# A change to a kernel

A Trainium2 kernel in raw Bass. Each change is traced through the code before it is run; then its result is given, and at the end why.

## The kernel

This version passes the check below. Parts that the changes do not touch are left out, as marked.

~~~python
from contextlib import ExitStack
import concourse.bass as bass
from concourse import mybir
P = 128
B = 4
S = 256
D = 256
T = B * S
TT = T // P
KT = D // P
QT = S // P
H0, K0 = 16, 128
E0 = H0 * K0
F = 1024
FT = F // P
# ... lines 16 to 24 left out
def wait(eng, sem, count):
    if isinstance(count, int) and count <= 0:
        return
    eng.wait_ge(sem, count)
class Core:
# ... lines 30 to 37 left out
        self.cols = self.sb("cols", [P, 2, P])
# ... lines 39 to 45 left out
    def load_projections(self, sp, layer, sem):
        ins, view = self.ins, "(t p) n -> p t n"
        if layer == 2:
            n = 64
            sp.dma_start(self.wq[:], ins["L2_xattn_Wq"].rearrange(view, p=P)).then_inc(sem, 16)
            sp.dma_start(self.wkv[:, :, 0:n], ins["L2_xattn_Wk"].rearrange(view, p=P)).then_inc(sem, 16)
            sp.dma_start(self.wkv[:, :, n:2 * n], ins["L2_xattn_Wv"].rearrange(view, p=P)).then_inc(sem, 16)
            sp.dma_start(self.bv_row[:, 0:n], ins["L2_xattn_bv"].rearrange("(o n) -> o n", o=1).broadcast_to([P, n])
                         ).then_inc(sem, 16)
            return 64
        sp.dma_start(self.wq[:], ins[f"L{layer}_xattn_q_w"].rearrange(view, p=P)).then_inc(sem, 16)
        sp.dma_start(self.wkv[:], ins[f"L{layer}_xattn_kv_w"].rearrange(view, p=P)).then_inc(sem, 16)
        sp.dma_start(self.bv_row[:], ins[f"L{layer}_xattn_kv_b"].rearrange("(o n) -> o n", o=1)
                     .broadcast_to([P, 2 * D])).then_inc(sem, 16)
# ... lines 60 to 63 left out
class Stage:
# ... lines 65 to 77 left out
    def psum(self, name, shape):
        return self.ctx.enter_context(self.core.nc.psum_tensor(f"{self.name}_{name}", shape, F32))
    def sem(self, name):
        self.sems.append(self.core.nc.alloc_semaphore(name=f"{self.name}_{name}"))
        return self.sems[-1]
    def slot_sems(self, name, count):
        return [self.sem(f"{name}{n}") for n in range(count)]
# ... lines 85 to 104 left out
def setup(core):
    nc, ins = core.nc, core.ins
    with core.stage("setup") as st:
        c_tok = st.sb("c_tok", [P, TT, D])
        rows = st.sb("rows", [P, 2, P])
# ... lines 110 to 113 left out
        ctx_in, rows_in, x_in = st.sem("ctx_in"), st.sem("rows_in"), st.sem("x_in")
        zeroed, ident_made, rows_zeroed = st.sem("zeroed"), st.sem("ident_made"), st.sem("rows_zeroed")
        cols_turned, ctx_turned, masked, mask_out = (
            st.sem("cols_turned"), st.sem("ctx_turned"), st.sem("masked"), st.sem("mask_out"))
        ctx_out, ctx_hi = st.sem("ctx_out"), st.sem("ctx_hi")
        with nc.Block() as block:
# ... lines 120 to 129 left out
            def _(act):
                act.wait_ge(rows_zeroed, 1)
                for name, (n, at, count) in PLACES.items():
# ... lines 133 to 136 left out
                    elif name == "L2_xattn_bk":
                        src = ins[name].rearrange("(c p) -> c p", c=1)
                        act.dma_start(rows[at:at + 1, n, 0:L2_BK], src).then_inc(rows_in, 16)
# ... lines 140 to 146 left out
            def _(pool):
                core.clear_used(pool)
                nc.gpsimd.memset(rows[:], 0.0).then_inc(rows_zeroed, 1)
# ... lines 150 to 188 left out
def turn(core, name, src, norm=None, eps=0.0, scale=None, offset=None, factor=1.0, ahead=None):
    nc, ident = core.nc, core.ident
    with core.stage(name) as st:
# ... lines 192 to 200 left out
        stats_done, mv_done, msq_done, base_done, power_set, rstd_done, normed_done, sc_done, tile_turned = [
            st.sem(n) for n in ("stats_done", "mv_done", "msq_done", "base_done", "power_set", "rstd_done",
                                "normed_done", "sc_done", "tile_turned")]
        z = type("Semaphores", (), {n: st.sem(n) for n in ("w_in0", "w_in1", "rows_in", "one_set", "split",
                                                           "hi_split", "chunk_out", "chunk_hi")})
        chunks = [(kt, slice(half * 512, (half + 1) * 512)) for half in range(2) for kt in range(KT)]
        with nc.Block() as block:
            if ahead is not None:
# ... lines 209 to 212 left out
                def _(act):
                    ahead.prepare_scalar(act, z)
                    act.wait_ge(sc_done, 1 if offset is None else 2)
                    for n, (kt, cols) in enumerate(chunks):
                        act.wait_ge(tile_turned, n + 1)
                        bias = 0.0 if offset is None else sc[:, KT + kt:KT + kt + 1]
                        nc.scalar.activation(core.xT[:, kt, cols], turned[:, n, :], ACT.Identity, bias=bias,
                                             scale=sc[:, kt:kt + 1]).then_inc(z.chunk_out, 1)
# ... lines 221 to 232 left out
            def _(dve):
                if scale is not None:
                    nc.vector.tensor_scalar(sc[:, 0:KT], scale, factor, None, ALU.mult).then_inc(sc_done, 1)
# ... lines 236 to 259 left out
                def trailing(n):
                    kt, cols = chunks[n]
# ... lines 262 to 264 left out
                for n, (kt, cols) in enumerate(chunks):
# ... lines 266 to 270 left out
                    nc.vector.tensor_copy(ahead.h_hi[:, kt, cols], core.xT[:, kt, cols]).then_inc(z.chunk_hi, 1)
# ... lines 272 to 286 left out
def steps(text):
    return [(w[0], int(w[1])) for w in text.split()]
# ... lines 289 to 294 left out
NK = S + 1
NKP = NK + 1
NPAIR = H0 // 2
PW = 2 * K0
class Turns:
# ... lines 300 to 316 left out
    def v_out(cls, p):
# ... lines 318 to 322 left out
class CrossBuffers:
# ... lines 324 to 334 left out
    def load_qk(self, sp, h, sem):
        for n, w in enumerate(("wq", "wk")):
            sp.dma_start(self.wqk_raw[:, n], self.input(w)[:, bass.ds(h * K0, K0)].rearrange("(t p) n -> p t n", p=P)
                         ).then_inc(sem, 16)
    def load_v(self, sp, p, sem):
        sp.dma_start(self.wv_raw[:], self.input("wv")[:, bass.ds(p * PW, PW)].rearrange("(t p) n -> p t n", p=P)
                     ).then_inc(sem, 16)
# ... lines 342 to 360 left out
    def prepare_pool(self, pool, z, part):
# ... lines 362 to 371 left out
        pool.wait_ge(z.split, part + 1)
        nc.gpsimd.tensor_tensor(lo, raw, hi.bitcast(F32), ALU.subtract)
def cross_attention0(core, i, w):
# ... lines 375 to 377 left out
    with core.stage(f"a{i}") as st:
# ... lines 379 to 381 left out
        q_hi, q_lo = st.sb("q_hi", [P, 2, T], F32R), st.sb("q_lo", [P, 2, T], F32R)
        k_hi, k_lo = st.sb("k_hi", [P, 2, B, NKP], F32R), st.sb("k_lo", [P, 2, B, NKP], F32R)
# ... lines 384 to 394 left out
        t_ps, o_ps = st.psum("t_ps", [P, 512]), st.psum("o_ps", [P, 512])
# ... lines 396 to 399 left out
        z = type("Semaphores", (), {n: st.sem(n) for n in sems})
# ... lines 401 to 412 left out
        with nc.Block() as block:
# ... lines 414 to 432 left out
            def _(pool):
                core.clear_used(pool)
                nc.gpsimd.memset(k_hi[:, :, :, NK:NKP].bitcast(F32), 0.0).then_inc(z.zero_set, 1)
                nc.gpsimd.memset(k_lo[:, :, :, NK:NKP].bitcast(F32), 0.0).then_inc(z.zero_set, 1)
# ... lines 437 to 448 left out
                def split_v(p):
                    pool.wait_ge(z.wv_in, 16 * p)
                    pool.wait_ge(z.turn_done, Turns.v_out(p - 1))
# ... lines 452 to 455 left out
                def split_o(p):
                    pool.wait_ge(z.wo_in, 16 * (p + 1))
                    if not (isinstance(p, int) and p == 0):
                        pool.wait_ge(z.turn_done, Turns.number_of_full(p - 1, 1, "Y", B - 1) + 1)
# ... lines 460 to 470 left out
                def key_bias(h, s):
                    wait(pool, z.s_done, B * (h - 1))
# ... lines 473 to 499 left out
            def _(act):
# ... lines 501 to 511 left out
                def step(kind, n, p, s, h):
                    u = B * h + n
                    if kind == "E":
                        act.wait_ge(z.max_done, u + 1)
                        wait(act, z.t_done, u - 1)
                        for qt in range(QT):
                            nc.scalar.activation(prob[:, n % 2, qt, 0:NK], s_ps[:, n % 2, qt, 0:NK], ACT.Exp,
                                                 bias=negmax[:, n % 2, qt:qt + 1],
                                                 accum_out=den[:, n % 2, qt:qt + 1]).then_inc(z.exp_done, 1)
                    elif kind == "G":
                        group(Turns.number(p, s, "G", n), Turns.bank(p, s, "G", n), h + 1, 1 - s, n)
                    elif kind == "C":
                        act.wait_ge(z.t_done, u + 1)
                        wait(act, z.v_done, u - 1)
                        nc.scalar.activation(pT_hi[:, n % 2], t_ps[:], ACT.Copy).then_inc(z.t_hi, 1)
                    elif kind == "H":
                        act.wait_ge(z.v_done, u + 1)
# ... lines 529 to 539 left out
            def _(dve):
# ... lines 541 to 544 left out
                def set_head(h, s):
                    wait(dve, z.o_lo, B * (h - 1))
                    nc.vector.tensor_scalar(hc[:, s], bias_cols[:, :, bass.ds(h, 1)].rearrange("p a o -> p (a o)"),
                                            1.0, None, ALU.mult).then_inc(z.head_set, 1)
                def set_pair(p):
                    if not (isinstance(p, int) and p == 0):
                        dve.wait_ge(z.turn_out, Turns.v_out(p - 1))
                    nc.vector.tensor_scalar(vb[:], w.vbias[:, bass.ds(p * PW, PW)], 1.0, None, ALU.mult
                                            ).then_inc(z.pair_set, 1)
                def group(number, bank, h, s, g):
                    dve.wait_ge(z.g_hi, 4 * h + g + 1)
                    ps = g_ps[:, bank]
                    if g < 2:
                        cols = slice(g * 512, (g + 1) * 512)
# ... lines 559 to 575 left out
                def step(kind, n, p, s, h, vs):
# ... lines 577 to 583 left out
                    elif kind == "N":
                        dve.wait_ge(z.exp_done, 2 * (u + 1))
# ... lines 586 to 600 left out
                    elif kind == "L":
                        dve.wait_ge(z.o_hi, u + 1)
                        cols = slice(n * S, (n + 1) * S)
# ... lines 604 to 636 left out
            def _(pe):
# ... lines 638 to 645 left out
                def group(number, bank, h, s, g):
# ... lines 647 to 649 left out
                    n, cols = g // 2, slice(g % 2 * 512, (g % 2 + 1) * 512)
# ... lines 651 to 664 left out
                def step(kind, n, p, s, h, vs):
# ... lines 666 to 668 left out
                    if kind == "S":
# ... lines 670 to 672 left out
                        wait(pe, z.exp_done, 2 * (u - 1))
                        for qt in range(QT):
                            cols = slice(n * S + qt * P, n * S + (qt + 1) * P)
# ... lines 676 to 691 left out
                    elif kind == "V":
# ... lines 693 to 700 left out
                        mm.then_inc(z.v_done, 1)
                    elif kind == "Y":
# ... lines 703 to 705 left out
                        for qt in range(QT):
                            cols = slice(n * S + qt * P, n * S + (qt + 1) * P)
# ... lines 708 to 722 left out
class MlpBuffers:
# ... lines 724 to 729 left out
        for half in range(2):
            src = self.core.ins[self.w1][:, half * (F // 2):(half + 1) * (F // 2)].rearrange("(t p) f -> p t f", p=P)
            sp.dma_start(self.w1_raw[:, half], src).then_inc((z.w_in0, z.w_in1)[half], 16)
    def prepare_scalar(self, act, z):
        for half in range(2):
            act.wait_ge((z.w_in0, z.w_in1)[half], 16)
            self.core.nc.scalar.activation(self.w1_hi[:, half], self.w1_raw[:, half], ACT.Copy).then_inc(z.hi_split, 1)
# ... lines 737 to 742 left out
def mlp(core, name, w, b1, w2, b2, gelu, next_layer=None, out=None):
    nc, ins = core.nc, core.ins
    with core.stage(name) as st:
# ... lines 746 to 750 left out
        w2_in, b2_in, w2_hi_done, w2_lo_done, h_done, h_out, hi_done, lo_done, y_done, y_out, x_ready, stored = [
            st.sem(n) for n in ("w2_in", "b2_in", "w2_hi_done", "w2_lo_done", "h_done", "h_out", "hi_done", "lo_done",
                                "y_done", "y_out", "x_ready", "stored")]
        next_in = st.sem("next_in")
# ... lines 755 to 757 left out
        with nc.Block() as block:
            @block.gpsimd
            def _(pool):
                core.clear_used(pool)
                for q in range(4):
                    part = slice(q * FT // 4, (q + 1) * FT // 4)
# ... lines 764 to 767 left out
            def _(sp):
# ... lines 769 to 772 left out
                if out is not None:
                    dst = out.rearrange("b (t p) d -> p (b t) d", p=P)
                    for t in range(0, TT, 2):
                        sp.wait_ge(y_out, t + 2)
                        sp.dma_start(dst[:, t:t + 2], core.x[:, t:t + 2]).then_inc(stored, 16)
                    sp.wait_ge(stored, 8 * TT)
            @block.tensor
            def _(pe):
# ... lines 781 to 785 left out
                for n in range(2 * FT):
# ... lines 787 to 790 left out
                    cols = slice(half * 512, (half + 1) * 512)
# ... lines 792 to 807 left out
            def _(act):
                for n in range(2 * FT):
# ... lines 810 to 814 left out
                    if 2 <= n < 6:
                        part = slice((n - 2) * FT // 4, (n - 1) * FT // 4)
                        act.wait_ge(w2_in, 16)
                        nc.scalar.activation(w2_hi[:, part], w2_raw[:, part], ACT.Copy).then_inc(w2_hi_done, 1)
# ... lines 819 to 844 left out
U = 4
class Small:
    def __init__(self, layer):
        self.layer, self.grouped = layer, layer == 2
        self.HD = 8 if self.grouped else 16
        self.NQ = 8 if self.grouped else 4
        self.quads = B * self.NQ
        self.kheads = 1 if self.grouped else 4
        self.NK = S if self.grouped else 2 * S
        self.NKT = self.NK // P
        self.W = 4 * self.HD
        self.VW = self.kheads * self.HD
        self.scale = self.HD ** -0.5 if self.grouped else 1.0 / self.HD
        self.MASK_ROW, self.MAX_ROW = 3 * self.HD, P - 1
def load_stacks(core, c, sp, q_stack, k_stack, q_st, k_st, i, s, q_in, k_in):
    HD = c.HD
    for n, part in enumerate((0, 0, 1)):
        sp.dma_start(q_st[n * HD:(n + 1) * HD, s].bitcast(F32),
                     q_stack[part, bass.ds(i * c.W, c.W), :].rearrange("(j d) t -> d j t", d=HD)).then_inc(q_in, 16)
    for n, part in enumerate((0, 1, 0)):
        sp.dma_start(k_st[n * HD:(n + 1) * HD, s].bitcast(F32),
                     k_stack[part, bass.ds(i * c.VW, c.VW), :].rearrange("(j d) t -> d j t", d=HD)).then_inc(k_in, 16)
    if not c.grouped:
        m = c.MASK_ROW
        sp.dma_start(k_st[m:m + 1, s].bitcast(F32),
                     core.maskrow[bass.ds(i // c.NQ, 1), :].rearrange("b (o t) -> b o t", o=1)
                     .broadcast_to([1, c.kheads, c.NK])).then_inc(k_in, 16)
def small_projections(core, c, q_stack, k_stack, v_all, q_st, k_st, v_st, mask):
    nc, ins, L = core.nc, core.ins, c.layer
    with core.stage(f"p{L}") as st:
# ... lines 875 to 878 left out
        KM = 1 if c.grouped else KT
        KP = 64 if c.grouped else P
        q_f, q_hi, q_lo = (st.sb("q_f", [P, KT, T]), st.sb("q_hi", [P, KT, T], F32R), st.sb("q_lo", [P, KT, T], F32R))
        k_f = st.sb("k_f", [KP, KM, B, n_k, S])
        k_hi, k_lo = st.sb("k_hi", [KP, KM, B, n_k, S], F32R), st.sb("k_lo", [KP, KM, B, n_k, S], F32R)
        qk_ps, v_ps = st.psum("qk_ps", [P, 4, 512]), st.psum("v_ps", [P, 4, 512])
        mask_in, qk_done, qk_f, qk_hi, qk_lo, v_done, v_out, stored = [
            st.sem(n) for n in ("mask_in", "qk_done", "qk_f", "qk_hi", "qk_lo", "v_done", "v_out",
                                "stored")]
        ones_set, stacks_zero, v_zero, rows_in, first_in = [
            st.sem(n) for n in ("ones_set", "stacks_zero", "v_zero", "rows_in", "first_in")]
# ... lines 890 to 900 left out
        groups = [(True, m, src, half) for m in range(KM) for src in range(n_k) for half in range(2)]
        groups += [(False, m, 0, half) for m in range(KT) for half in range(2)]
        tiles = [(src, t) for src in range(n_k) for t in range(TT)]
        def places(part_q, part_k, g):
            is_k, m, src, half = groups[g]
            if is_k:
                return part_k[:, m, 2 * half:2 * half + 2, src, :]
            return part_q[:, m, half * 512:(half + 1) * 512]
        def store(part, is_k, m):
            if is_k:
                return (k_stack[part].rearrange("(b c) t -> c b t", b=B)[m * KP:(m + 1) * KP],
                        (k_hi, k_lo)[part][:, m].rearrange("p b s t -> p b (s t)"))
            return (q_stack[part].rearrange("(b c) t -> c b t", b=B)[m * P:(m + 1) * P],
                    (q_hi, q_lo)[part][:, m].rearrange("p (b t) -> p b t", b=B))
        with nc.Block() as block:
            @block.gpsimd
            def _(pool):
                core.clear_used(pool)
                nc.gpsimd.memset(ones[:], 1.0).then_inc(ones_set, 1)
                nc.gpsimd.memset(v_st[:], 0.0).then_inc(v_zero, 1)
                nc.gpsimd.memset(q_st[:].bitcast(F32), 0.0).then_inc(stacks_zero, 1)
                nc.gpsimd.memset(k_st[:].bitcast(F32), 0.0).then_inc(stacks_zero, 1)
                pool.wait_ge(v_zero, 1)
                nc.gpsimd.memset(v_st[:, :, :, :, c.HD:c.HD + 1], 1.0)
            @block.sync
            def _(sp):
                if c.grouped:
                    sp.dma_start(mask[:], ins["mask_Bx1xSxS2_ff0"].rearrange("b o (t p) k -> p (b o t) k", p=P)
                                 ).then_inc(mask_in, 16)
                n = 0
                for g, (is_k, m, _, _) in enumerate(groups):
                    if g + 1 == len(groups) or groups[g + 1][:2] != (is_k, m):
                        for part in range(2):
                            sp.wait_ge((qk_hi, qk_lo)[part], g + 1)
                            dst, src = store(part, is_k, m)
                            sp.dma_start(dst, src.bitcast(F32)).then_inc(stored, 16)
# ... lines 937 to 940 left out
                if not c.grouped:
                    m = c.MASK_ROW
                    sp.dma_start(q_st[m:m + 1].bitcast(F32).rearrange("o u j t -> o (u j t)").rearrange(
                        "o (a n) -> o a n", n=512), row.broadcast_to([1, U * 2, 512])).then_inc(rows_in, 16)
                m = c.MAX_ROW
                sp.dma_start(k_st[m:m + 1].bitcast(F32).rearrange("o u j t -> o (u j t)").rearrange(
                    "o (a n) -> o a n", n=256), row[:, :, 0:256].broadcast_to([1, U * c.kheads * c.NK // 256, 256])
                    ).then_inc(rows_in, 16)
                sp.wait_ge(stored, 16 * n)
                sp.wait_ge(rows_in, 16 if c.grouped else 32)
                for i in range(2):
                    load_stacks(core, c, sp, q_stack, k_stack, q_st, k_st, i, i, first_in, first_in)
                if c.grouped:
                    sp.wait_ge(mask_in, 16)
                sp.wait_ge(first_in, 2 * 16 * (6 if c.grouped else 7))
            @block.tensor
            def _(pe):
                for g, (is_k, m, src, half) in enumerate(groups):
                    if g >= 4:
                        pe.wait_ge(qk_f, g - 3)
                    rhs = core.xT if not is_k or src else core.cT
                    for kt in range(KT):
                        lhs = k_cols(kt, m) if is_k else wq[:, kt, m * P:(m + 1) * P]
                        mm = nc.tensor.matmul(qk_ps[0:KP if is_k else P, g % 4], lhs,
                                              rhs[:, kt, half * 512:(half + 1) * 512],
                                              start=(kt == 0), stop=(kt == KT - 1))
                    mm.then_inc(qk_done, 1)
                for n, (src, t) in enumerate(tiles):
                    if n >= 4:
                        pe.wait_ge(v_out, n - 3)
                    lhs = (core.cT, core.xT)[src]
                    for kt in range(KT):
                        mm = nc.tensor.matmul(v_ps[:, n % 4, 0:KW], lhs[:, kt, t * P:(t + 1) * P], v_cols(kt),
                                              start=(kt == 0), stop=(kt == KT - 1))
                    mm.then_inc(v_done, 1)
            @block.vector
            def _(dve):
                for g, (is_k, m, src, half) in enumerate(groups):
                    dve.wait_ge(qk_done, g + 1)
                    ps, out = qk_ps[0:KP if is_k else P, g % 4], places(q_f, k_f, g)
                    if is_k:
                        nc.vector.tensor_scalar(out, ps.rearrange("p (b t) -> p b t", t=S), bk[0:KP, m:m + 1], None,
                                                ALU.add).then_inc(qk_f, 1)
                    else:
                        nc.vector.tensor_scalar(out, ps, bq[:, m:m + 1], c.scale, ALU.add, ALU.mult
                                                ).then_inc(qk_f, 1)
                    if g:
                        dve.wait_ge(qk_hi, g)
                        nc.vector.tensor_tensor(places(q_lo, k_lo, g - 1), places(q_f, k_f, g - 1),
                                                places(q_hi, k_hi, g - 1).bitcast(F32), ALU.subtract
                                                ).then_inc(qk_lo, 1)
                dve.wait_ge(qk_hi, len(groups))
                g = len(groups) - 1
                nc.vector.tensor_tensor(places(q_lo, k_lo, g), places(q_f, k_f, g),
                                        places(q_hi, k_hi, g).bitcast(F32), ALU.subtract).then_inc(qk_lo, 1)
                for n, (src, t) in enumerate(tiles):
                    dve.wait_ge(v_done, n + 1)
                    b, kt = t // QT, QT * src + t % QT
                    out = v_all[:, b * c.NQ:(b + 1) * c.NQ, kt, :]
                    nc.vector.tensor_tensor(out, v_ps[:, n % 4, 0:KW].rearrange("p (g w) -> p g w", w=c.VW),
                                            v_bias.rearrange("p (g w) -> p g w", w=c.VW), ALU.add).then_inc(v_out, 1)
            @block.scalar
            def _(act):
# ... lines 1004 to 1016 stand in the diff
        KW = 64
        wq, wkv, bv_row = core.wq, core.wkv, core.bv_row
        KP = KW
        q_f, q_hi, q_lo = (st.sb("q_f", [P, KT, T]), st.sb("q_hi", [P, KT, T], F32R), st.sb("q_lo", [P, KT, T], F32R))
# ... lines 1021 to 1030 stand in the diff
        v_bias = bv_row[:, 0:KW]
        groups = [(True, 0, half) for half in range(2)] + [(False, m, half) for m in range(KT) for half in range(2)]
        def places(part_q, part_k, g):
            is_k, m, half = groups[g]
            cols = slice(half * 512, (half + 1) * 512)
            return part_k[:, cols] if is_k else part_q[:, m, cols]
# ... lines 1037 to 1048 stand in the diff
                core.clear_used(pool)
                nc.gpsimd.memset(v_st[:], 0.0).then_inc(v_zero, 1)
                pool.wait_ge(v_zero, 1)
                nc.gpsimd.memset(v_st[:, :, :, c.HD:c.HD + 1], 1.0).then_inc(v_ones, 1)
            @block.sync
# ... lines 1054 to 1068 stand in the diff
                for g, (is_k, m, half) in enumerate(groups):
                    if g >= 4:
                        pe.wait_ge(qk_f, g - 3)
                    rhs = core.cT if is_k else core.xT
                    for kt in range(KT):
                        lhs = k_cols(kt) if is_k else wq[:, kt, m * P:(m + 1) * P]
                        mm = nc.tensor.matmul(qk_ps[0:KP if is_k else P, g % 4], lhs,
                                              rhs[:, kt, half * 512:(half + 1) * 512],
                                              start=(kt == 0), stop=(kt == KT - 1))
                    mm.then_inc(qk_done, 1)
                for t in range(TT):
                    if t >= 4:
                        pe.wait_ge(v_out, t - 3)
                    for kt in range(KT):
                        mm = nc.tensor.matmul(v_ps[:, t % 4, 0:KW], core.cT[:, kt, t * P:(t + 1) * P], v_cols(kt),
                                              start=(kt == 0), stop=(kt == KT - 1))
                    mm.then_inc(v_done, 1)
            @block.vector
            def _(dve):
                for g, (is_k, m, half) in enumerate(groups):
                    dve.wait_ge(qk_done, g + 1)
                    ps, out = qk_ps[0:KP if is_k else P, g % 4], places(q_f, k_f, g)
                    if is_k:
                        nc.vector.tensor_scalar(out, ps, bk[0:KP, m:m + 1], None, ALU.add).then_inc(qk_f, 1)
                    else:
                        nc.vector.tensor_scalar(out, ps, bq[:, m:m + 1], c.scale, ALU.add, ALU.mult
                                                ).then_inc(qk_f, 1)
                    if g:
                        dve.wait_ge(qk_hi, g)
                        nc.vector.tensor_tensor(places(q_lo, k_lo, g - 1), places(q_f, k_f, g - 1),
                                                places(q_hi, k_hi, g - 1).bitcast(F32), ALU.subtract
                                                ).then_inc(qk_lo, 1)
                dve.wait_ge(qk_hi, len(groups))
                g = len(groups) - 1
                nc.vector.tensor_tensor(places(q_lo, k_lo, g), places(q_f, k_f, g),
                                        places(q_hi, k_hi, g).bitcast(F32), ALU.subtract).then_inc(qk_lo, 1)
                dve.wait_ge(v_ones, 1)
                for t in range(TT):
                    dve.wait_ge(v_done, t + 1)
                    b, kt = t // QT, t % QT
                    nc.vector.tensor_tensor(v_st[:, b * c.NQ:(b + 1) * c.NQ, kt, 0:c.HD],
                                            v_ps[:, t % 4, 0:KW].rearrange("p (g w) -> p g w", w=c.HD),
                                            v_bias.rearrange("p (g w) -> p g w", w=c.HD), ALU.add).then_inc(v_out, 1)
            @block.scalar
            def _(act):
                for g in range(len(groups)):
                    act.wait_ge(qk_f, g + 1)
                    nc.scalar.activation(places(q_hi, k_hi, g), places(q_f, k_f, g), ACT.Copy).then_inc(qk_hi, 1)
# ... lines 1117 to 1123 stand in the diff
        for i in range(c.quads + 3):
            body(i, i if i < c.quads else None, i - 1 if 1 <= i <= c.quads else None, i - 2 if 2 <= i < c.quads + 2
                 else None)
    with core.stage(f"s{L}") as st:
        mx = st.sb("mx", [P, 2, NH, QT])
        masked = st.sb("masked", [P, 2, NH, QT, S])
        below = st.sb("below", [P, 2, NH, QT, S])
        probT = st.sb("probT", [P, 2, NH, NKT, S])
# ... lines 1132 to 1139 stand in the diff
        batch_in = st.slot_sems("batch_in", B)
# ... lines 1141 to 1150 stand in the diff
                for i in range(c.quads):
                    for h in range(NH):
                        u = NH * i + h
                        pool.wait_ge(z.max_done, QT * (u + 1))
                        wait(pool, z.t_done, u - 2 * NH + 1)
                        for qt in range(QT):
                            nc.gpsimd.tensor_scalar(below[:, i % 2, h, qt], masked[:, i % 2, h, qt], -1.0,
                                                    mx[:, i % 2, h, qt:qt + 1], ALU.mult, ALU.add
                                                    ).then_inc(z.below_done, 1)
            @block.scalar
            def _(act):
                def body(i, first, second, third):
                    for kind, n in act_steps:
                        if kind == "E" and second is not None:
# ... lines 1165 to 1176 stand in the diff
                def maxima(i, pair):
                    dve.wait_ge(z.s_done, 2 * i + pair + 1)
                    for h in range(2 * pair, 2 * pair + 2):
                        wait(dve, z.below_done, QT * (NH * (i - 2) + h + 1))
                        for qt in range(QT):
                            nc.vector.tensor_tensor_reduce(
                                out=masked[:, i % 2, h, qt], in0=s_ps[:, h, qt], in1=mask[:, i // NQ * QT + qt],
                                scale=1.0, scalar=-3.0e38, op0=ALU.add, op1=ALU.max,
                                accum_out=mx[:, i % 2, h, qt:qt + 1]).then_inc(z.max_done, 1)
# ... lines 1186 to 1192 stand in the diff
                        o_all[:, :, i].rearrange("p t (j d) -> p t j d", d=HD), xv[:, :, :, 0:HD],
                        rden[:].rearrange("p t (j o) -> p t j o", o=1).broadcast_to([P, QT, NH, HD]), ALU.mult
                        ).then_inc(z.x_out, 1)
                def body(i, first, second, third):
                    for kind, n in dve_steps:
                        if kind == "S" and first is not None:
                            maxima(first, n)
                        elif kind == "X" and third is not None:
                            outputs(third)
                rounds(body)
            @block.tensor
            def _(pe):
                def scores(i, pair):
# ... lines 1206 to 1211 stand in the diff
                            rows = slice(32 * h, 32 * h + 3 * HD)
                            mm = nc.tensor.matmul(s_ps[:, h, qt], q_st[rows, b, g, qt * P:(qt + 1) * P],
                                                  k_st[rows, b, g], start=True, stop=True)
                    mm.then_inc(z.s_done, 1)
# ... lines 1216 to 1233 stand in the diff
                def outputs(i):
                    pe.wait_ge(z.o_out, i + 1)
                    wait(pe, z.x_out, i)
                    for qt in range(QT):
                        mm = nc.tensor.transpose(x_ps[:, qt * P:(qt + 1) * P], oT[:, qt * P:(qt + 1) * P],
                                                 core.ident[:])
                    mm.then_inc(z.x_done, 1)
                def body(i, first, second, third):
                    for kind, n in pe_steps:
                        if kind == "S" and first is not None:
                            scores(first, n)
                        elif kind == "T" and second is not None:
                            turned(second, n)
                        elif kind == "P" and third is not None:
                            values(third, n)
                        elif kind == "X" and third is not None:
                            outputs(third)
                rounds(body)
def small_attention(core, c, q_stack, k_stack, v_all, o_all, q_st, k_st, v_st, mask):
    nc, L = core.nc, c.layer
    HD, NKT, KH = c.HD, c.NKT, c.kheads
    NM = 8
    NS = 4 if c.grouped else 8
    NE = 2 if c.grouped else 4
    LQ, LK = 3, 3 if c.grouped else 4
    if c.grouped:
        pe_steps, act_steps = steps("S0 E0 M0 S1 P0 S2 P1 S3 E1 X0"), steps("E0 O0 E1")
        dve_steps = steps("S0 M0 S1 S2 S3 X0")
    else:
        pe_steps = steps("S0 E0 S1 M0 P0 S2 P1 S3 E1 S4 P2 S5 E2 S6 P3 S7 E3 X0")
        act_steps, dve_steps = steps("E0 E1 E2 O0 E3"), steps("S0 S1 S2 M0 S3 S4 S5 S6 S7 X0")
    def turned(i):
        return not isinstance(i, int) or 1 <= i <= c.quads
    def iterations(body):
        def flags(i):
            return i < c.quads, 2 <= i <= c.quads + 1, i >= 3
        def run(eng):
            loops = (c.quads - 2 - U) // U
            for i in range(U):
                body(i // U, i, i % U, *flags(i), i + 2 < c.quads)
            with eng.Fori(1, 1 + loops) as r:
                for s in range(U):
                    body(r, U * r + s, s, True, True, True, True)
            for i in range(U * (1 + loops), c.quads + 3):
                body(i // U, i, i % U, *flags(i), i + 2 < c.quads)
        return run
    with core.stage(f"s{L}") as st:
        mx = st.sb("mx", [P, U, NM])
        mxT = st.sb("mxT", [NM, U, P], F32R)
        probT = st.sb("probT", [P, U, NE, 2 * 512])
        oT = st.sb("oT", [P, S])
        rden = st.sb("rden", [P, QT, 4])
        s_ps = st.psum("s_ps", [P, 2, 512])
        st_ps = st.psum("st_ps", [P, 4, 512])
        o_ps, x_ps = st.psum("o_ps", [P, 512]), st.psum("x_ps", [P, 512])
        names = ("v_in", "s_done", "max_done",
                 "mx_turned", "mx_out", "row_in", "st_done", "exp_done", "o_done", "o_out", "x_done", "rden_done",
                 "x_out", "mask_turned", "mask_hi", "mask_lo", "mask_set")
        z = type("Semaphores", (), {n: st.sem(n) for n in names})
        q_in, k_in = st.slot_sems("q_in", U), st.slot_sems("k_in", U)
        if c.grouped:
            mT_hi, mT_lo = st.sb("mT_hi", [P, B, NKT, S], F32R), st.sb("mT_lo", [P, B, NKT, S], F32R)
# ... lines 1296 to 1299 left out
        def prob_of(slot, j, kt):
            e, at = (kt, j * S) if c.grouped else (j, kt * S)
            return probT[:, slot, e, at:at + S]
        with nc.Block() as block:
            @block.sync
            def _(sp):
                def load(i, s):
                    wait(sp, z.st_done, NE * (i - 3))
                    load_stacks(core, c, sp, q_stack, k_stack, q_st, k_st, i, s, q_in[s], k_in[s])
                def body(r, i, s, st1, st2, st3, ahead):
                    if turned(i):
                        sp.wait_ge(z.mx_out, i)
                        m, s1 = c.MAX_ROW, (s + 3) % U
                        sp.dma_start(q_st[m:m + 1, s1].bitcast(F32).rearrange("o j (t n) -> o (j t) n", n=P),
# ... lines 1314 to 1318 left out
            def _(pool):
                core.clear_used(pool)
                def body(r, i, s, st1, st2, st3, ahead):
                    if st1:
                        if c.grouped:
                            wait(pool, z.max_done, NM * (i - 3))
                            nc.gpsimd.tensor_copy(mask_st[:, s], mask[:, bass.ds((i // c.NQ) * QT, QT)]
                                                  ).then_inc(z.mask_set, 1)
                        wait(pool, z.o_done, i - 3)
                        src = v_all[:, bass.ds(i, 1)].rearrange("p o k (j d) -> p (o k) j d", d=HD)
                        nc.gpsimd.tensor_copy(v_st[:, s, :, :, 0:HD], src).then_inc(z.v_in, 1)
                iterations(body)(pool)
            @block.scalar
            def _(act):
                if c.grouped:
                    for b in range(B):
                        act.wait_ge(z.mask_turned, b + 1)
                        nc.scalar.activation(mT_hi[:, b].rearrange("p k t -> p (k t)"), st_ps[:, b], ACT.Copy
                                             ).then_inc(z.mask_hi, 1)
                def step(kind, n, i, s, st1, st2, st3):
                    if kind == "O" and st3:
                        act.wait_ge(z.o_done, i - 2)
                        wait(act, z.x_done, i - 3)
                        nc.scalar.activation(oT[:], o_ps[:, 0:S], ACT.Copy).then_inc(z.o_out, 1)
                    elif kind == "E" and st2:
                        act.wait_ge(z.st_done, NE * (i - 2) + n + 1)
                        nc.scalar.activation(probT[:, (s + 2) % U, n],
                                             st_ps[:, 2 * (n % 2):2 * (n % 2) + 2].rearrange("p k t -> p (k t)"),
                                             ACT.Exp).then_inc(z.exp_done, 1)
# ... lines 1348 to 1352 left out
            def _(dve):
                if c.grouped:
                    nc.vector.tensor_copy(ident_r[:], core.ident[:]).then_inc(z.mask_lo, 1)
                    for b in range(B):
                        dve.wait_ge(z.mask_hi, b + 1)
                        nc.vector.tensor_tensor(mT_lo[:, b].rearrange("p k t -> p (k t)"), st_ps[:, b],
                                                mT_hi[:, b].bitcast(F32).rearrange("p k t -> p (k t)"), ALU.subtract
                                                ).then_inc(z.mask_lo, 1)
                def maxima(n, i, s):
# ... lines 1362 to 1368 left out
                    qt, pair = n % 2, n // 2
# ... lines 1370 to 1372 left out
                    for jj in range(2):
                        m = QT * (2 * pair + jj) + qt
                        nc.vector.tensor_tensor_reduce(
                            out=masked[:, n % 2, jj], in0=s_ps[:, n % 2, jj * S:(jj + 1) * S],
                            in1=mask_st[:, s, qt],
                            scale=1.0, scalar=-3.0e38, op0=ALU.add, op1=ALU.max,
                            accum_out=mx[:, s, m:m + 1]).then_inc(z.max_done, 1)
                def outputs(i):
                    dve.wait_ge(z.x_done, i - 2)
                    wait(dve, z.x_out, i - 3)
                    xv = x_ps[:, 0:S].rearrange("p (t j w) -> p t j w", t=QT, j=4)
                    nc.vector.reciprocal(rden[:], xv[:, :, :, HD]).then_inc(z.rden_done, 1)
                    dve.wait_ge(z.rden_done, i - 2)
                    nc.vector.tensor_tensor(
                        o_all[:, :, bass.ds(i - 3, 1)].rearrange("p t g (j d) -> p t (g j) d", d=HD),
                        xv[:, :, :, 0:HD], rden[:].rearrange("p t (j o) -> p t j o", o=1)
                        .broadcast_to([P, QT, 4, HD]), ALU.mult).then_inc(z.x_out, 1)
                def body(r, i, s, st1, st2, st3, ahead):
                    if st1:
                        wait(dve, z.mx_turned, i - 3)
                    for kind, n in dve_steps:
# ... lines 1394 to 1397 left out
                        if kind == "M" and turned(i):
                            dve.wait_ge(z.mx_turned, i)
                            wait(dve, z.row_in, 16 * (i - 3))
                            nc.vector.tensor_scalar(mxT[:, (s + 3) % U], x_ps[0:NM, S:S + P], -1.0, None, ALU.mult
# ... lines 1402 to 1404 left out
            def _(pe):
                if c.grouped:
                    for b in range(B):
                        for kt in range(NKT):
                            for qt in range(QT):
                                at = kt * S + qt * P
                                mm = nc.tensor.transpose(st_ps[:, b, at:at + P],
                                                         mask[:, b * QT + qt, kt * P:(kt + 1) * P], core.ident[:])
                        mm.then_inc(z.mask_turned, 1)
                    pe.wait_ge(z.mask_lo, B + 1)
                def scores(n, i, s, r):
# ... lines 1416 to 1421 left out
                    if c.grouped:
                        qt, pair = n % 2, n // 2
                        for jj in range(2):
                            mm = nc.tensor.matmul(s_ps[:, n % 2, jj * S:(jj + 1) * S],
                                                  q_st[0:m, s, 2 * pair + jj, qt * P:(qt + 1) * P], k_st[0:m, s, 0],
# ... lines 1427 to 1432 left out
                def shifted(n, i, s):
                    if n == 0:
                        pe.wait_ge(z.row_in, 16 * (i - 1))
                    wait(pe, z.exp_done, NE * (i - 2) + n - 1)
# ... lines 1437 to 1452 left out
                def values(kt, i, s):
                    if kt == 0:
                        pe.wait_ge(z.exp_done, NE * (i - 2))
                        pe.wait_ge(z.v_in, i - 2)
                        wait(pe, z.o_out, i - 3)
# ... lines 1458 to 1462 left out
                def body(r, i, s, st1, st2, st3, ahead):
                    for kind, n in pe_steps:
# ... lines 1465 to 1470 left out
                        elif kind == "X" and st3:
                            pe.wait_ge(z.o_out, i - 2)
                            wait(pe, z.mx_out, min(i, c.quads) if isinstance(i, int) else i)
                            wait(pe, z.x_out, i - 3)
# ... lines 1475 to 1478 left out
                        elif kind == "M" and turned(i):
                            pe.wait_ge(z.max_done, NM * i)
                            wait(pe, z.x_out, i - 3)
# ... lines 1482 to 1485 left out
def project_out(core, name, c, o_all, wo, bo, dst):
    nc, ins = core.nc, core.ins
    with core.stage(name) as st:
        w_sb, b_row = st.sb("w", [P, KT, D]), st.sb("b_row", [P, D])
        t_ps, y_ps = st.psum("t_ps", [P, 4, 512]), st.psum("y_ps", [P, 4, 512])
        w_in, b_in, turned, t_out, x_ready, y_done, y_out = [
            st.sem(n) for n in ("w_in", "b_in", "turned", "t_out", "x_ready", "y_done", "y_out")]
# ... lines 1493 to 1534 left out
def final_norm(core, name, gamma, beta, next_layer):
    nc, ins = core.nc, core.ins
    with core.stage(name) as st:
# ... lines 1538 to 1540 left out
        rows_in, stats_done, mv_done, base_done, power_set, rstd_done, x_norm, x_scaled = [
            st.sem(n) for n in ("rows_in", "stats_done", "mv_done", "base_done", "power_set", "rstd_done", "x_norm",
                                "x_scaled")]
        next_in = st.sem("next_in")
# ... lines 1545 to 1578 left out
def small_layer(core, layer, wo, bo, out=None):
# ... lines 1580 to 1586 left out
    q_stack = nc.dram_tensor(f"q_stack{layer}", q_shape, F32).ap()
    k_stack = nc.dram_tensor(f"k_stack{layer}", k_shape, F32).ap()
    with core.stage(f"a{layer}", holds_others=True) as outer:
        a_tok = core.x if c.grouped else outer.sb("a_tok", [P, TT, D])
        with core.stage(f"l{layer}", holds_others=True) as st:
            o_all = st.sb("o_all", [P, QT, c.quads, c.W])
            if c.grouped:
                q_st, k_st = (st.sb(n, [P, B, c.NQ, S], F32R) for n in ("q_st", "k_st"))
                v_st = st.sb("v_st", [P, c.quads, c.NKT, 32])
# ... lines 1596 to 1598 left out
            else:
                v_all = st.sb("v_all", [P, c.quads, c.NKT, c.VW])
                q_st = st.sb("q_st", [P, U, 4, S], F32R)
                k_st = st.sb("k_st", [P, U, c.kheads, c.NK], F32R)
                v_st = st.sb("v_st", [P, U, c.NKT, c.kheads, 32])
# ... lines 1604 to 1608 left out
        else:
            name = f"L{layer}_xattn_%s"
            norm_and_mlp(core, layer, a_tok, name % "mlp_w1", name % "mlp_b1", name % "mlp_w2", name % "mlp_b2",
                         ACT.Gelu_apprx_tanh, 2 if layer == 1 else None, out, norm="rms", eps=EPS,
                         scale=columns(core, name % "postnorm_w"))
# ... lines 1614 to 1645 left out
~~~

## The check

Each version is built for the chip and then run in the instruction-level simulator with its race detector on. The run must end, and the outputs must be finite and agree with the reference within bounds. A version can fail by a data race, a semaphore race, a deadlock, NaN or inf, wrong values, a read of memory that it has not written, or a refusal by the build. The simulator fills memory that was never written with NaN and refuses most reads of bytes that still belong to an earlier tile.

## Change 1, to the kernel above

~~~diff
--- before.py
+++ after.py
@@ -1004,13 +1004,14 @@
                 for g in range(len(groups)):
                     act.wait_ge(qk_f, g + 1)
                     nc.scalar.activation(places(q_hi, k_hi, g), places(q_f, k_f, g), ACT.Copy).then_inc(qk_hi, 1)
-def load_wide(c, sp, q_stack, k_stack, q_st, k_st, b, sem):
+def load_keys(c, sp, k_stack, k_st, b, sem):
     for j in range(4):
-        rows, cols = slice(32 * j, 32 * j + 3 * c.HD), slice(b * S, (b + 1) * S)
-        sp.dma_start(k_st[rows, b].bitcast(F32), k_stack[:, :, :, cols].rearrange("g n d t -> (n d) g t")
-                     ).then_inc(sem, 16)
-        sp.dma_start(q_st[rows, b].bitcast(F32), q_stack[:, j, :, :, cols].rearrange("g n d t -> (n d) g t")
-                     ).then_inc(sem, 16)
+        sp.dma_start(k_st[32 * j:32 * j + 3 * c.HD, b].bitcast(F32),
+                     k_stack[:, :, :, b * S:(b + 1) * S].rearrange("g n d t -> (n d) g t")).then_inc(sem, 16)
+def load_queries(c, sp, q_stack, q_st, b, gs, sem):
+    for j in range(4):
+        sp.dma_start(q_st[32 * j:32 * j + 3 * c.HD, b, gs].bitcast(F32),
+                     q_stack[gs, j, :, :, b * S:(b + 1) * S].rearrange("g n d t -> (n d) g t")).then_inc(sem, 16)
 def wide_projections(core, c, q_stack, k_stack, q_st, k_st, v_st, mask):
     nc, ins, L = core.nc, core.ins, c.layer
     with core.stage(f"p{L}") as st:
@@ -1021,10 +1022,10 @@
         k_f = st.sb("k_f", [KP, T])
         k_hi, k_lo = st.sb("k_hi", [KP, T], F32R), st.sb("k_lo", [KP, T], F32R)
         qk_ps, v_ps = st.psum("qk_ps", [P, 4, 512]), st.psum("v_ps", [P, 4, 512])
-        mask_in, qk_done, qk_f, qk_hi, qk_lo, v_done, v_out, stored = [
-            st.sem(n) for n in ("mask_in", "qk_done", "qk_f", "qk_hi", "qk_lo", "v_done", "v_out",
-                                "stored")]
+        mask_in, qk_done, qk_f, qk_hi, qk_lo, v_done, v_out = [
+            st.sem(n) for n in ("mask_in", "qk_done", "qk_f", "qk_hi", "qk_lo", "v_done", "v_out")]
         v_zero, v_ones, first_in = [st.sem(n) for n in ("v_zero", "v_ones", "first_in")]
+        k_stored, q_stored = st.sem("k_stored"), st.slot_sems("q_stored", KT)
         bq, bk = columns(core, f"L{L}_xattn_bq"), columns(core, f"L{L}_xattn_bk")
         k_cols = lambda kt: wkv[:, kt, 0:KW]
         v_cols = lambda kt: wkv[:, kt, KW:2 * KW]
@@ -1037,12 +1038,11 @@
         def store(sp, part, is_k, m):
             if is_k:
                 for n in ((0, 2), (1,))[part]:
-                    sp.dma_start(k_stack[:, n], (k_hi, k_lo)[part][:].bitcast(F32)).then_inc(stored, 16)
-                return 2 - part
+                    sp.dma_start(k_stack[:, n], (k_hi, k_lo)[part][:].bitcast(F32)).then_inc(k_stored, 16)
+                return
             heads = q_stack.rearrange("g j n d t -> (g j) n d t")[P // c.HD * m:P // c.HD * (m + 1)]
             for n in ((0, 1), (2,))[part]:
-                sp.dma_start(heads[:, n], (q_hi, q_lo)[part][:, m].bitcast(F32)).then_inc(stored, 16)
-            return 2 - part
+                sp.dma_start(heads[:, n], (q_hi, q_lo)[part][:, m].bitcast(F32)).then_inc(q_stored[m], 16)
         with nc.Block() as block:
             @block.gpsimd
             def _(pool):
@@ -1054,15 +1054,20 @@
             def _(sp):
                 sp.dma_start(mask[:], ins["mask_Bx1xSxS2_ff0"].rearrange("b o (t p) k -> p (b o t) k", p=P)
                              ).then_inc(mask_in, 16)
-                n = 0
-                for g, (is_k, m, half) in enumerate(groups):
-                    if half == 1:
-                        for part in range(2):
-                            sp.wait_ge((qk_hi, qk_lo)[part], g + 1)
-                            n += store(sp, part, is_k, m)
-                sp.wait_ge(stored, 16 * n)
-                load_wide(c, sp, q_stack, k_stack, q_st, k_st, 0, first_in)
+                def stores(g):
+                    is_k, m, _ = groups[g]
+                    for part in range(2):
+                        sp.wait_ge((qk_hi, qk_lo)[part], g + 1)
+                        store(sp, part, is_k, m)
+                stores(1)
+                stores(3)
+                sp.wait_ge(k_stored, 16 * 3)
+                load_keys(c, sp, k_stack, k_st, 0, first_in)
+                stores(5)
+                sp.wait_ge(q_stored[0], 16 * 3)
+                load_queries(c, sp, q_stack, q_st, 0, slice(0, c.NQ // 2), first_in)
                 sp.wait_ge(mask_in, 16)
+                sp.wait_ge(q_stored[1], 16 * 3)
                 sp.wait_ge(first_in, 16 * 8)
             @block.tensor
             def _(pe):
@@ -1117,7 +1122,7 @@
 def wide_attention(core, c, q_stack, k_stack, o_all, q_st, k_st, v_st, mask):
     nc, L = core.nc, c.layer
     HD, NQ, NKT, NH = c.HD, c.NQ, c.NKT, 4
-    pe_steps = steps("S0 T0 P0 T1 S1 T2 P1 T3 X0")
+    pe_steps = steps("S0 S1 T0 T1 P0 P1 T2 T3 X0")
     act_steps = steps("E0 E1 O0 E2 E3")
     dve_steps = steps("S0 S1 X0")
     def rounds(body):
@@ -1132,8 +1137,9 @@
         oT = st.sb("oT", [P, S])
         rden = st.sb("rden", [P, QT, NH])
         s_ps = st.psum("s_ps", [P, NH, QT, S])
-        st_ps = st.psum("st_ps", [P, 2, NKT, S])
-        o_ps, x_ps = st.psum("o_ps", [P, 512]), st.psum("x_ps", [P, 512])
+        st_ps = st.psum("st_ps", [P, 3, NKT, S])
+        ox_ps = st.psum("ox_ps", [P, 2, S])
+        o_ps, x_ps = ox_ps[:, 0], ox_ps[:, 1]
         names = ("s_done", "max_done", "below_done", "t_done", "exp_done", "o_done", "o_out", "x_done", "rden_done",
                  "x_out")
         z = type("Semaphores", (), {n: st.sem(n) for n in names})
@@ -1141,10 +1147,10 @@
         with nc.Block() as block:
             @block.sync
             def _(sp):
+                load_queries(c, sp, q_stack, q_st, 0, slice(NQ // 2, NQ), batch_in[0])
                 for b in range(1, B):
-                    load_wide(c, sp, q_stack, k_stack, q_st, k_st, b, batch_in[b])
-                for b in range(1, B):
-                    sp.wait_ge(batch_in[b], 16 * 8)
+                    load_keys(c, sp, k_stack, k_st, b, batch_in[b])
+                    load_queries(c, sp, q_stack, q_st, b, slice(0, NQ), batch_in[b])
             @block.gpsimd
             def _(pool):
                 core.clear_used(pool)
@@ -1165,12 +1171,12 @@
                             u = NH * second + n
                             act.wait_ge(z.t_done, u + 1)
                             wait(act, z.o_done, second - 1)
-                            nc.scalar.activation(probT[:, second % 2, n], st_ps[:, u % 2], ACT.Exp, scale=-1.0
+                            nc.scalar.activation(probT[:, second % 2, n], st_ps[:, u % 3], ACT.Exp, scale=-1.0
                                                  ).then_inc(z.exp_done, 1)
                         elif kind == "O" and third is not None:
                             act.wait_ge(z.o_done, third + 1)
                             wait(act, z.x_done, third)
-                            nc.scalar.activation(oT[:], o_ps[:, 0:S], ACT.Copy).then_inc(z.o_out, 1)
+                            nc.scalar.activation(oT[:], o_ps, ACT.Copy).then_inc(z.o_out, 1)
                 rounds(body)
             @block.vector
             def _(dve):
@@ -1186,7 +1192,7 @@
                 def outputs(i):
                     dve.wait_ge(z.x_done, i + 1)
                     wait(dve, z.x_out, i)
-                    xv = x_ps[:, 0:S].rearrange("p (t j w) -> p t j w", t=QT, j=NH)
+                    xv = x_ps.rearrange("p (t j w) -> p t j w", t=QT, j=NH)
                     nc.vector.reciprocal(rden[:], xv[:, :, :, HD]).then_inc(z.rden_done, 1)
                     dve.wait_ge(z.rden_done, i + 1)
                     nc.vector.tensor_tensor(
@@ -1206,6 +1212,8 @@
                     b, g = i // NQ, i % NQ
                     if b and g == 0 and pair == 0:
                         pe.wait_ge(batch_in[b], 16 * 8)
+                    if b == 0 and g == NQ // 2 and pair == 0:
+                        pe.wait_ge(batch_in[0], 16 * 4)
                     wait(pe, z.max_done, QT * (NH * (i - 1) + 2 * pair + 2))
                     for qt in range(QT):
                         for h in range(2 * pair, 2 * pair + 2):
@@ -1216,18 +1224,18 @@
                 def turned(i, h):
                     u = NH * i + h
                     pe.wait_ge(z.below_done, QT * (u + 1))
-                    wait(pe, z.exp_done, u - 1)
+                    wait(pe, z.exp_done, u - 2)
                     for kt in range(NKT):
                         for qt in range(QT):
-                            mm = nc.tensor.transpose(st_ps[:, u % 2, kt, qt * P:(qt + 1) * P],
+                            mm = nc.tensor.transpose(st_ps[:, u % 3, kt, qt * P:(qt + 1) * P],
                                                      below[:, i % 2, h, qt, kt * P:(kt + 1) * P], core.ident[:])
                     mm.then_inc(z.t_done, 1)
                 def values(i, kt):
                     if kt == 0:
                         pe.wait_ge(z.exp_done, NH * (i + 1))
-                        wait(pe, z.o_out, i)
+                        wait(pe, z.x_out, i)
                     for h in range(NH):
-                        mm = nc.tensor.matmul(o_ps[32 * h:32 * h + 32, 0:S], v_st[:, i, kt], probT[:, i % 2, h, kt],
+                        mm = nc.tensor.matmul(ox_ps[32 * h:32 * h + 32, 0], v_st[:, i, kt], probT[:, i % 2, h, kt],
                                               start=(kt == 0), stop=(kt == NKT - 1))
                     if kt == NKT - 1:
                         mm.then_inc(z.o_done, 1)
~~~

### Trace

1. The diff in order.
 - `load_wide` splits into `load_keys` and `load_queries`; the latter takes a quad range `gs`.
 - `stored` is replaced by `k_stored` and `q_stored[0..1]`; `store` increments these.
 - The SP block of `wide_projections` becomes `stores(1)`, `stores(3)`, key load, `stores(5)`, half query load, waits.
 - `pe_steps` is reordered to `S0 S1 T0 T1 P0 P1 T2 T3 X0`.
 - `st_ps` grows from 2 to 3 slots; `o_ps` and `x_ps` become halves of `ox_ps`.
 - The SP block of `wide_attention` loads quads 4..7 of batch 0 on `batch_in[0]`; its final waits go.
 - `u % 2` becomes `u % 3` in ACT and PE; the exp wait becomes `u - 2`.
 - PE gains a wait on `batch_in[0]`; `values` waits `x_out` instead of `o_out`.

2. Store counts. `groups` is K half 0, K half 1, Q m=0 halves 0 and 1, Q m=1 halves 0 and 1, so indices 1, 3, 5 are the closing halves. `stores(1)` waits `qk_hi` and `qk_lo` at 2, issuing two DMAs for part 0 and one for part 1: `k_stored` ends at 48, the value waited for. `stores(3)` waits 4 and gives `q_stored[0]` 48; `stores(5)` waits 6 and gives `q_stored[1]` 48. Every wait on `k_stored` or `q_stored` asks for the total of its semaphore, so no partial completion can meet it. All nine stores are awaited before the stage ends, so `q_hi`, `q_lo`, `k_hi` and `k_lo` are not freed under a live DMA.

3. Could the early loads read DRAM before it is written? `load_keys` follows the `k_stored` wait. `load_queries(..., slice(0, 4))` follows `q_stored[0]`. With HD = 8, `P // c.HD` is 16 heads per m; heads are `(g j)` with four j, so m=0 holds g 0..3 exactly. `stores(5)` may still be writing heads 16..31, which are g 4..7, disjoint in DRAM. The later load of g 4..7 follows the stage in which SP waited `q_stored[1]` at 48. Ordered.

4. `first_in`: four key DMAs plus four query DMAs give 128, the wait `16 * 8`. SBUF rows are 32j to 32j+23 as before, and `scores` reads `slice(32 * h, 32 * h + 3 * HD)`, the same 24 rows. Destination shape [24, 4, 256] matches the source `(n d) g t` = [24, 4, 256]; merging n and d uses the same strides as the old code, since only g is sliced.

5. Second half of batch 0: `batch_in[0]` receives 4 increments of 16. PE waits 64 at b = 0, g = 4, pair 0, before any matmul on quad 4. Quads 0..3 use the part already awaited. While PE reads q_st[..., 0, 0:4], SP writes q_st[..., 0, 4:8]: separate bytes. For i = 8, 16, 24 PE waits `batch_in[b]` at 128, which is four keys plus four queries. Do the removed SP waits leave anything unfinished at the end? PE meets all four totals, so every load has landed before PE finishes.

6. PSUM space: `s_ps` 4*2*256*4 = 8 KiB, 4 banks; `st_ps` 3*2*256*4 = 6 KiB, 3 banks; `ox_ps` 2 KiB, 1 bank. That is 8 banks, exactly the 16 KiB the Trainium skill's PSUM page gives. Each `st_ps` slot is one whole bank.

7. Three slots. `turned` for u writes slot u % 3, last held by u-3. `exp_done` at u-2 means exps 0..u-3 are complete. u = 2 skips the wait; u = 3 waits 1 (exp 0 has read slot 0); u = 127 waits 125 (exp 124, slot 1 = 127 % 3). ACT reads `u % 3` after `t_done` u+1. Same slot on both sides, and PE and ACT never meet in one bank.

8. Shared bank `ox_ps`: can two engines be in it together? Take quad i. `values(i, 0)` waits `x_out` at i, so DVE has finished `outputs(i-1)`. That DVE step waited `x_done` i, and PE issued that transpose only after `o_out` i, so ACT's copy of quad i-1 is finished too; the removed `o_out` wait is implied. ACT reads `o_ps` after `o_done` i+1. PE's `outputs(i)` waits `o_out` i+1 before writing the other half. DVE reads after `x_done` i+1, and its `x_out` increment is on the last reader, with the reciprocal awaited through `rden_done`. The accesses form one chain, so there is no collision.

9. Could `start` flags in the shared bank wipe a partial sum? The PSUM page says `first_mm` clears bits over bank × written quadrants. `values` kt=0 clears quadrant h for each h separately; kt=1 adds in the same quadrant. P0 and P1 are adjacent in `pe_steps`, with nothing between in that bank. The X transposes come after the whole group and its copy, clearing only bits; the data of the o half is no longer needed. At the next quad, kt=0 starts anew, after `x_out` has protected the x half.

10. Deadlock, with new PE order. Round i:
 - S0, S1 for quad i need `max_done` of quad i-1, from the prior DVE round.
 - T0, T1 for quad i-1 need exps E1, E2 of quad i-2. ACT's round i-1 has O0(i-3) before E2; it needs P1(i-3), issued in PE round i-1.
 - P0 needs E3(i-2) and `x_out` i-2, that is DVE's X(i-3), whose PE transpose ended round i-1. DVE precedes it by maxima(i-1), needing scores of round i-1 and below(i-3); Pool needs maxima(i-3) and T of quad i-5 for that.
 - T2 needs E3(i-2). T3 needs E0(i-1), whose T0 was issued this round and whose `o_done` wait is i-2, met by values(i-3).
 - X0(i-2) needs O0(i-2), after E0 and E1 of this round, both with transposes already issued.
 Round 1: T3 has u = 3, waits `exp_done` 1, and E0(0) waits only `t_done` 1. The last rounds drop S and then T, removing waits. No cycle.

11. Other buffers under the order: `probT[second % 2]` is rewritten after `o_done` second-1, so values(second-2) has read it. `below` is rewritten after `t_done` u-7, so T of u-8 is done. `oT` is rewritten after `x_done` third. These do not depend on step order.

12. Operands: `o_ps` is a [128, 256] view into `oT[:]` of [P, 256]; `x_ps` splits as 2*4*32 = 256; the matmul output `ox_ps[32h:32h+32, 0]` is [32, 256] for v_st 32 columns and 256 moving columns, starting on a quadrant. Only TensorE, ACT and DVE touch it. Any other caller of `load_wide` in omitted lines cannot be seen; both printed calls were replaced.

13. The riskiest new access is the `values` write into the bank shared with `x_ps`; it is closed by `wait(pe, z.x_out, i)` together with the `o_out` wait in PE `outputs`. No fault was found in counts, banks, regions or order, so the forecast is a pass.

Verdict before the run: it passes the check (chance of passing: 92 in 100).

### Result

The version passed the check.

## Why change 1 passed

A near version failed with a semaphore race:

~~~text
SemaphoreRace: SP (I-10860) waits for semaphore $198 p2_q_stored >= 48, which can be met by SP (I-10845) (incremented it to 16), SP (I-10846) (incremented it to 32), SP (I-10848) (incremented it to 48) and also by SP (I-10855) (incremented it to 64), SP (I-10856) (incremented it to 80), SP (I-10858) (incremented it to 96): on hardware the wait may pass after either.
~~~

From that version to this one:

~~~diff
--- before.py
+++ after.py
@@ -1026,5 +1026,5 @@
             st.sem(n) for n in ("mask_in", "qk_done", "qk_f", "qk_hi", "qk_lo", "v_done", "v_out")]
         v_zero, v_ones, first_in = [st.sem(n) for n in ("v_zero", "v_ones", "first_in")]
-        k_stored, q_stored = st.sem("k_stored"), st.sem("q_stored")
+        k_stored, q_stored = st.sem("k_stored"), st.slot_sems("q_stored", KT)
         bq, bk = columns(core, f"L{L}_xattn_bq"), columns(core, f"L{L}_xattn_bk")
         k_cols = lambda kt: wkv[:, kt, 0:KW]
@@ -1043,5 +1043,5 @@
             heads = q_stack.rearrange("g j n d t -> (g j) n d t")[P // c.HD * m:P // c.HD * (m + 1)]
             for n in ((0, 1), (2,))[part]:
-                sp.dma_start(heads[:, n], (q_hi, q_lo)[part][:, m].bitcast(F32)).then_inc(q_stored, 16)
+                sp.dma_start(heads[:, n], (q_hi, q_lo)[part][:, m].bitcast(F32)).then_inc(q_stored[m], 16)
         with nc.Block() as block:
             @block.gpsimd
@@ -1065,8 +1065,8 @@
                 load_keys(c, sp, k_stack, k_st, 0, first_in)
                 stores(5)
-                sp.wait_ge(q_stored, 16 * 3)
+                sp.wait_ge(q_stored[0], 16 * 3)
                 load_queries(c, sp, q_stack, q_st, 0, slice(0, c.NQ // 2), first_in)
                 sp.wait_ge(mask_in, 16)
-                sp.wait_ge(q_stored, 16 * 6)
+                sp.wait_ge(q_stored[1], 16 * 3)
                 sp.wait_ge(first_in, 16 * 8)
             @block.tensor
~~~

The easiest place to break was the SP queue's early load of queries: `load_queries(c, sp, q_stack, q_st, 0, slice(0, c.NQ // 2), first_in)` reads DRAM for quads 0 to 3 while the three DMAs of `stores(5)` may still be in flight. The load is sound only if `sp.wait_ge(q_stored[0], 16 * 3)` means that the three DMAs of `stores(3)` have landed. `st.slot_sems("q_stored", KT)` and `.then_inc(q_stored[m], 16)` make it so: only three DMAs, 48 in all, reach that semaphore.

The near version had one `q_stored` for all six DMAs. Its message shows the wait for 48 reachable by I-10845, I-10846 and I-10848, and also by I-10855, I-10856 and I-10858, which take the count to 96. Those are two groups of three: `stores(3)` and `stores(5)`, the only calls whose DMAs increment `q_stored`. Issue order on SP does not decide which finish first. The rule stands in the message, and the Trainium skill's DMA page agrees: two DMAs in flight on one semaphore can fill each other's count. On a chip the near version could read `q_stack` before it was written (not run).

The shared `ox_ps` bank is kept by `wait(pe, z.x_out, i)` and by the `o_out` wait in PE's `outputs`.

The trace in hindsight. The forecast was right. Step 2 decided it: each `k_stored` and `q_stored[m]` wait asks for 48, the whole of three increments of 16. Step 3 added that heads 0 to 15 are g 0 to 3, apart from what `stores(5)` writes. Recounted: `first_in` 128, `batch_in[0]` 64, the other batches 128, banks 4 + 3 + 1 = 8, and u = 127 waiting 125 on slot 1. Steps 3 and 4 take the DRAM shapes from the views, since the shape lines are left out. The run settles, for the simulator only, the doubts over the cycle of steps in step 10 and the shared bank in steps 8 and 9.

To carry over. When a load is moved ahead of some of the stores still in flight, count every increment that can reach the awaited semaphore before the wait passes, leaving out any that is ordered after the increments the wait counts. A wait for less than that total does not tell which DMAs landed, so a group awaited alone then needs its own semaphore.
